# A change to a kernel

A Trainium2 kernel in raw Bass. Each change is traced through the code before it is run; then its result is given, and at the end why.

## The inputs

From the reference program:

~~~python
kernel_name = 'mk_gnn_preln_d2_gnn_r8_6b447d'
~~~

The reference program's inputs, by name, type and shape:

~~~text
x: float32 [1250, 512]
src: int32 [40000]
dst: int32 [40000]
edge_type_32: int32 [40000]
edge_weight1: float32 [40000, 1]
L0_gnn_bases: float32 [8, 512, 512]
L0_gnn_w_comp: float32 [32, 8]
L0_gnn_h_bias: float32 [512]
L1_gnn_W: float32 [512, 512]
L1_gnn_b: float32 [512]
~~~

## The kernel

This version passes the check below. Parts that the changes do not touch are left out, as marked.

~~~python
import concourse.bass as bass
from concourse import mybir
from contextlib import ExitStack
import math
def gnn_kernel(nc, x, src, dst, etype, ew, bases, w_comp, h_bias, W1, b1, out):
    f32, bf16, f16 = mybir.dt.float32, mybir.dt.bfloat16, mybir.dt.float16
    i32, u32, u16 = mybir.dt.int32, mybir.dt.uint32, mybir.dt.uint16
    ALU = mybir.AluOpType
    ACT = mybir.ActivationFunctionType
    AX = mybir.AxisListType
    P = 128
    N, D = x.shape
    E = src.shape[0]
    R, NB = w_comp.shape
    FT = D // P
    NT = -(-N // P)
    XROWS = [min(P, N - P * i) for i in range(NT)]
    EP, EC = 125, E // 125
    assert EP * EC == E
    ECUT = [(0, 112), (112, EP)]
    PAD_DST = float(1 << 20)
    EPS = 1e-5
    HUP = 2.0 ** 11
    ZDOWN = 2.0 ** -27
    FAC = 4096.0
    TN = 64
    HA = NT // 2
    NTI = 2 * NT
    PORDER = [5, 4, 6, 9, 3, 7, 2, 8, 1, 0]
    PAIR = [(2 * p, NTI - 1 - 2 * p) for p in range(NT)]
    PAIR_OF = [t // 2 if t % 2 == 0 else (NTI - 1 - t) // 2 for t in range(NTI)]
    TORDER = [t for p in PORDER for t in sorted(PAIR[p])]
    TROWS = [min(TN, N - TN * t) for t in range(NTI)]
    ROWS = [TN + TROWS[b] for a, b in PAIR]
    assert all(TROWS[a] == TN for a, b in PAIR)
    COL = [0] * NT
    for n, i in enumerate(sorted(range(NT), key=lambda i: -ROWS[i])):
        COL[i] = P * n
    def tile_col(t):
        return COL[PAIR_OF[t]] + TN * (t % 2)
    def halves(i):
        return [(TN * t, TROWS[t], TN * (t % 2)) for t in PAIR[i]]
    def share(i):
        lo, hi = (math.sqrt(min(TN * k, N) / N) for k in (i, i + 1))
        return hi - lo
    SLOTS = [-(-int(E * share(i) + 2.0 * math.sqrt(E * share(i) * (1 - share(i)))) // P) for i in TORDER]
    WIN = [min(TN, 3 + math.ceil(1.2 * P * 2 * math.sqrt(N * min(TN * (i + 1), N)) / E)) for i in TORDER]
    S0 = [sum(SLOTS[:r]) for r in range(NTI)]
    SL = sum(SLOTS)
    LAST = [S0[r] + SLOTS[r] - 1 for r in range(NTI)]
    TILE_AT = [r for r in range(NTI) for _ in range(SLOTS[r])]
    C0 = -(-SL // P)
    SLP = C0 * P
    REP = 14
    WMAX = max(WIN)
    UN = 8
    ROW = 2 * D + P
    BQ = 4
    BATCHES = [(s, min(BQ, S0[r] + SLOTS[r] - s), r) for r in range(NTI) for s in range(S0[r], S0[r] + SLOTS[r], BQ)]
    BATCH_AT = [n for n, (s, k, r) in enumerate(BATCHES) for _ in range(k)]
    SRING = 3
    WPACK, WBITS, WLOAD = 4, 6, 6
    assert TN <= 1 << WBITS
    VB = 8
    VN = SLP // VB
    NVAL = -(-SL // VB)
    VEARLY = 3
    FOUR = P // R
    SPG = VB // FOUR
    TRING = 3
    TAHEAD = 8
    SLV = NVAL * VB
    CE, LNA = 24, 4
    assert VB * VEARLY <= CE
    QL = NT - 1
    EARLY_I = [QL - 1 if e < 3 else QL for e in range(QL)]
    EITEMS = [(e, q, t) for e in range(QL - 1) for q in range(EARLY_I[e]) for t in range(2)]
    EKEPT = [(QL - 1, q, t) for q in range(EARLY_I[QL - 1]) for t in range(2)]
    TAIL = [PORDER[QL - 1], PORDER[QL]] + PORDER[0:QL - 1]
    H0 = S0[NTI - 2]
    HC = SL - H0
    HK = 13
    NHIST = -(-HC // HK)
    rec_d = nc.dram_tensor("edge_records", [E + P, 4], f32, kind="Internal").ap()
    tab0_d = nc.dram_tensor("rows_layer0", [N, ROW], f16, kind="Internal").ap()
    xbase_d = nc.dram_tensor("x_base", [N, D], f32, kind="Internal").ap()
    x1_d = nc.dram_tensor("x_layer1", [N, D], f32, kind="Internal").ap()
    types_d = nc.dram_tensor("types_by_slot", [SLP, P], bf16, kind="Internal").ap()
    cext_d = nc.dram_tensor("counts_any_order", [2, P, NT * N], f16, kind="Internal").ap()
    ctx = ExitStack()
    with ctx:
        def sb(name, shape, dt):
            return ctx.enter_context(nc.sbuf_tensor(name, shape, dt))
        def sem(name):
            return ctx.enter_context(nc.semaphore(name))
        room_b = sb("room_b", [P, (NB + 2) * FT * D], f32)
        base_in = room_b[:, :].rearrange("p (n f o) -> p n f o", f=FT, o=D)
        base_hl = room_b[:, 0:NB * FT * D].bitcast(f16).rearrange("p (n s f o) -> p n s f o", s=2, f=FT, o=D)
        zt0 = sb("zt0", [P, FT * NB * P], f32)
        zt_words = [zt0[:, :], room_b[:, NB * FT * D:(NB + 2) * FT * D]]
        zt = [z.bitcast(f16).rearrange("p (s f b n) -> p s f b n", s=2, f=FT, b=NB) for z in zt_words]
        gath = sb("gath", [P, UN, ROW], f16)
# ... lines 103 to 105 left out
        C = room_c[:, :].bitcast(f16).rearrange("p (a d) -> p a d", a=NT)
# ... lines 107 to 148 left out
        SQ_EW, SQ_WC, SQ_W, SQ_B, SQ_BASE, NSQ = 0, 1, 2, 3, 4, 4 + NB
# ... lines 150 to 153 left out
        SC_V, SC_W, SC_U, SC_BASE, NSC = range(5)
# ... lines 155 to 160 left out
        def carve(words, at=0):
            state = [at]
            def take(dt, n):
                a = state[0]
                state[0] += n if dt in (f32, i32, u32) else -(-n // 2)
                assert state[0] <= words.shape[1], (state[0], words.shape)
                return words[:, a:state[0]].bitcast(dt)
            return take
# ... lines 169 to 171 left out
        TZ = 5
# ... lines 173 to 212 left out
        NSAME = SL - REP
# ... lines 214 to 224 left out
        PS = ctx.enter_context(nc.psum_tensor("PS", [P, 8, D], f32))
        CB, PB, MB, PB2 = 4, 5, 6, 7
        PBANK = [(PB, PB2)[q % 2] for q in range(NT)]
        def table_of(i):
            return table_z[0:XROWS[i], i, :, :] if i < TZ else table_c[0:XROWS[i], i - TZ, :, :]
        def zbank(f):
            return PS[:, f, :].rearrange("p (b n) -> p b n", n=TN)
        NV = 20
        STEPS = [[] for _ in range(SL + NV)]
        PROD = [[] for _ in range(SL + NV)]
        EARLY = [[] for _ in range(SL + NV)]
        NM = 3 * NB * FT
        SQ_SETUP, SC_AT, WT_AT = 4, [7, 36], 40
        BS_AT = [9, 11, 13, 15, 17, 19, 21, 23]
        SQ_AT = [0, 0, 0, 1, 34]
# ... lines 240 to 256 left out
        HIST_AT = 150
# ... lines 258 to 261 left out
        DEG_AT = LAST[NTI - 3] + 4
        STEPS[DEG_AT].append(("deg", 0))
        def place_products():
            GATHER, LAND, FREE, READY, RESERVE, FIRST = 5.8, 12.0, 14.0, 15.0, 14, 26
            def edge_units(s):
                return 12 * (NB * WIN[TILE_AT[s]] / D + 0.02) + 0.4
# ... lines 268 to 351 left out
        VEND = max(s for s, ss in enumerate(STEPS) if ss or PROD[s]) + 1
        SHARED = []
# ... lines 354 to 434 left out
        s_hb = sem("s_hb")
        s_x1 = sem("s_x1")
        s_x1_out = [sem("s_x1_out0"), sem("s_x1_out1")]
        s_bn = sem("s_bn")
# ... lines 439 to 446 left out
        s_u = sem("s_u")
        s_ub = sem("s_ub")
        s_histoh = sem("s_histoh")
        s_hist = sem("s_hist")
        s_histd = sem("s_histd")
        s_gpart = sem("s_gpart")
        s_evac = sem("s_evac")
        s_sum = sem("s_sum")
        s_degsum = sem("s_degsum")
        s_sqrt = sem("s_sqrt")
        s_dis = sem("s_dis")
        s_uhi = sem("s_uhi")
        s_uev = sem("s_uev")
        s_back = sem("s_back")
        s_cext = sem("s_cext")
        s_fin = sem("s_fin")
        s_relu = sem("s_relu")
        s_res = sem("s_res")
        s_out = sem("s_out")
        s_any_m = sem("s_any_m")
        s_any_v = sem("s_any_v")
        s_any_g = sem("s_any_g")
        s_any_sel = sem("s_any_sel")
        s_any_z = sem("s_any_z")
        s_any_zc = sem("s_any_zc")
        s_any_p = sem("s_any_p")
        s_any_msg = sem("s_any_msg")
        s_any_oh = sem("s_any_oh")
        s_any_x = sem("s_any_x")
        s_any_xa = sem("s_any_xa")
        s_any_c = sem("s_any_c")
        s_any_ca = sem("s_any_ca")
        s_any_xi = sem("s_any_xi")
        s_any_fin = sem("s_any_fin")
        s_any_out = sem("s_any_out")
        s_any_zero = sem("s_any_zero")
        block = ctx.enter_context(nc.Block())
        def shared_free(eng, use):
            n = SHARED.index(use)
            kind, k = SHARED[n - 1] if n else ("first", 0)
            if kind == "look":
                eng.wait_ge(s_vsum, k + 1)
            elif kind == "turn":
                eng.wait_ge(s_hlo, k + 1)
            elif kind == "proj":
                eng.wait_ge(s_ub, k + 1)
            elif kind == "wt":
                eng.wait_ge(s_wlo, k + 1)
            elif kind == "hist":
                eng.wait_ge(s_histd, k + 1)
            elif kind == "largest":
                eng.wait_ge(s_sqd, k + 1)
            else:
                eng.wait_ge(s_sqread, k + 1)
        def u_full(q):
            return u_t[:, q + 1, :] if q + 1 < NT else h_t[:, :]
        def u_part(q, s):
            return u_t[:, q, :].bitcast(f16)[:, D * s:D * (s + 1)]
        def begun_row(e):
            return zt_words[0][:, D * e:D * (e + 1)]
        def begun_bank(e):
            return PB2 if e % 2 else PB
        take_n = carve(u_t[:, :, :].rearrange("p t d -> p (t d)"), (NT - 3) * D)
        hist_u, hist_i, hist_s, hist_p, hist_1, hist_2 = (take_n(u32 if k == 0 else f32, HC) for k in range(6))
        hist_m = hist_s
        oh_h = carve(u_t[:, :, :].rearrange("p t d -> p (t d)"), (NT - 2) * D)(bf16, HK * (P + NT)).rearrange(
            "p (k c) -> p k c", k=HK)
        def out_tmp(i):
            return room_b[:, D * (i % 8):D * (i % 8 + 1)]
        cext = room_b[:, FT * NB * D // 4:FT * NB * D // 4 + NT * N].bitcast(f16).rearrange(
            "p (s a d) -> p s a d", s=2, a=NT)
        any_take = carve(gath_flat.bitcast(f32), ROW // 2)
        any_d = any_take(f32, NT * P)[0:EP, :].rearrange("p (a d) -> p a d", d=P)
        any_s = any_take(f32, NT * P)[0:EP, :].rearrange("p (a d) -> p a d", d=P)
        any_sel = any_take(f32, NB * TN)[0:EP, :].rearrange("p (b n) -> p b n", n=TN)
        any_h = val[:, :, :].rearrange("p t b -> p (t b)")[0:EP, 0:D]
        any_msg = val[:, :, :].rearrange("p t b -> p (t b)")[0:EP, D:2 * D]
        any_zt = zt_words[0].rearrange("p (f b n) -> p f b n", f=FT, b=NB)
        any_x = u_t
        any_c = room_c[:, :].bitcast(u16).rearrange("p (a d) -> p a d", a=NT)
        any_stage = gath_flat.bitcast(f32)[:, ROW // 2:ROW // 2 + N // 2].bitcast(f16)
# ... lines 528 to 535 left out
        x_row = h_t
        def final(i):
            q = PORDER.index(i)
            return gath_flat.bitcast(f32)[:, D * q:D * (q + 1)] if q < QL else x1_t[:, QL % 2, :]
        FBANK = [PB, 0, 1, 2, 3, CB, MB, PB2, PB, 0]
        @block.sync
        def _(sp):
# ... lines 543 to 548 left out
            def load_base(n):
                sp.dma_start(base_in[:, n + 2, :, :], bases[n, :, :].rearrange("(f p) o -> p f o", p=P)).then_inc(s_bin[n], 16)
# ... lines 551 to 559 left out
            def load_types(v):
                if v:
                    sp.wait_ge(s_oht, v - TRING + 1 if v >= TAHEAD + TRING else 1)
                for t in range(FOUR):
                    s = VB * v + SPG * t
                    sp.dma_start(types[R * t:R * (t + 1), v % TRING, :],
                                 types_d[s:s + SPG, :].rearrange("(p j) e -> p (j e)", p=1).to_broadcast([R, SPG * P])).then_inc(
                                     s_types[v % TRING], 16)
# ... lines 568 to 606 left out
            def load_x(q):
                for d, n, p in halves(PORDER[q]):
                    sp.dma_start(x1_t[p:p + n, q % 2, :], xbase_d[d:d + n, :]).then_inc(s_xb[q % 2], 16)
            sp.wait_ge(s_tab0, 16 * (NT + 3))
# ... lines 611 to 617 left out
            def keep_x1(q):
                sp.wait_ge(s_x1, q + 1)
                for d, n, p in halves(PORDER[q]):
                    sp.dma_start(x1_d[d:d + n, :], x1_t[p:p + n, q % 2, :]).then_inc(s_x1_out[q % 2], 16)
                if q + 2 < NT:
                    sp.wait_ge(s_x1_out[q % 2], 32 * (q // 2 + 1))
                    sp.wait_ge(s_stat1, q + 1)
                    sp.wait_ge(s_h1, q + 1)
                    load_x(q + 2)
            for s in range(VEND):
                for kind, k in STEPS[s]:
                    if kind == "types" and TAHEAD + TRING <= k + TRING < NVAL:
                        load_types(k + TRING)
                    elif kind == "x1" and k < NT - 1:
                        keep_x1(k)
            for k in range(2):
                sp.wait_ge(s_x1_out[k], 32 * len(range(k, NT - 1, 2)))
            sp.wait_ge(s_used, SL)
            for i in TAIL:
                if i != PORDER[QL]:
                    for d, n, p in halves(i):
                        sp.dma_start(final(i)[p:p + n, :], x1_d[d:d + n, :]).then_inc(s_back, 16)
            sp.wait_ge(s_prod, NT)
            with sp.If(any_order > 0):
                for k in range(2):
                    sp.dma_start(cext[:, k, :, :].rearrange("p a d -> p (a d)"), cext_d[k, :, :]).then_inc(s_cext, 16)
            for t, i in enumerate(TAIL):
                sp.wait_ge(s_res, t + 1)
                for d, n, p in halves(i):
                    sp.dma_start(out[d:d + n, :], final(i)[p:p + n, :]).then_inc(s_out, 16)
            sp.wait_ge(s_out, 32 * NT)
        @block.gpsimd
        def _(pool):
            g = nc.gpsimd
            g.iota(iota_i, pattern=[[1, P]], base=0, channel_multiplier=0).then_inc(s_iota, 1)
            g.iota(part_i, pattern=[[0, 1]], base=0, channel_multiplier=1).then_inc(s_iota, 1)
            g.memset(past, 0.0).then_inc(s_iota, 1)
            pool.wait_ge(s_iota, 3)
            g.memset(past[:, 1:2], PAD_DST).then_inc(s_rec, 1)
            for r, i in enumerate(TORDER):
                before = TORDER[r - 1] if r else None
                g.memset(start_v[:, r:r + 1], float(S0[r]))
                g.memset(d_base[:, r:r + 1], float(TN * i - (TN * before if r else 0)))
                g.memset(d_win[:, r:r + 1], float(WIN[r] - (WIN[r - 1] if r else 0)))
            for r in range(NTI):
                last = g.memset(win_c[:, S0[r]:S0[r] + SLOTS[r] if r + 1 < NTI else SLV], float(WIN[r]))
            last.then_inc(s_iota, 1)
            for r in range(NTI):
                if SLOTS[r] > 1:
                    g.memset(gap_max[:, S0[r]:LAST[r]], float(WIN[r]))
            for r in range(NTI):
                last = g.memset(gap_max[:, LAST[r]:LAST[r] + 1], float(WIN[r] - TN if r + 1 < NTI else TN - TROWS[TORDER[r]]))
            last.then_inc(s_gap, 1)
            pool.wait_ge(s_rec_out, 48)
            pool.wait_ge(s_offs, 1)
            for c in range(C0):
                pool.indirect_dma_start(
                    out=padr[:, c, :, :].rearrange("p e k -> p (e k)"), out_offset=None, in_=rec_d[:, :],
                    in_offset=bass.IndirectOffsetOnAxis(ap=offs[:, c:c + 1], axis=0)).then_inc(s_padr, 16)
            for i in range(NT):
                pool.wait_ge(s_h0hi, i + 1)
                t = table_of(i)
                g.tensor_tensor(t[:, 1, :], x_in[0:XROWS[i], i, :], t[:, 0, :], ALU.subtract).then_inc(s_h0lo_pool, 1)
            pool.wait_ge(s_tab0, 16 * (NT + 3))
            pool.wait_ge(s_flag, 1)
            any_order = pool.value_load(flag[0:1, 0:1], min_val=0, max_val=1)
            with pool.If(any_order > 0):
                with pool.Fori(0, EC) as j:
                    pool.wait_ge(s_any_v, j * 8 + 5)
                    pool.nop(nofuse=True)
                    pool.indirect_dma_start(
                        out=gath[0:EP, 0, :], out_offset=None, in_=tab0_d[:, :],
                        in_offset=bass.IndirectOffsetOnAxis(ap=any_src[:, 0:1], axis=0)).then_inc(s_any_g, 16)
                    pool.indirect_dma_start(
                        out=any_wc[:, :], out_offset=None, in_=w_comp[:, :],
                        in_offset=bass.IndirectOffsetOnAxis(ap=any_typ[:, 0:1], axis=0)).then_inc(s_any_g, 16)
                    pool.wait_ge(s_any_g, (j + 1) * 32)
                pool.wait_ge(s_any_out, 96 * NT)
            def gather(s):
                if s >= UN:
                    pool.wait_ge(s_used, s - UN + 1)
                pool.indirect_dma_start(
                    out=gath[:, s % UN, :], out_offset=None, in_=tab0_d[:, :],
                    in_offset=bass.IndirectOffsetOnAxis(ap=srcs[:, s:s + 1], axis=0)).then_inc(s_gathered[s % UN], 16)
            pool.wait_ge(s_srcs, 1)
            for s in range(SL):
                if s == 5:
                    pool.wait_ge(s_cols, 1)
                gather(s)
        @block.scalar
        def _(act):
            a = nc.scalar
            for lo, hi in ECUT:
                act.dma_start(e_src[lo:hi, :], src.rearrange("(p c) -> p c", p=EP)[lo:hi, :]).then_inc(s_edges, 16)
            for lo, hi in ECUT:
                act.dma_start(e_wt[lo:hi, :], ew.rearrange("(p c) k -> p (c k)", p=EP)[lo:hi, :]).then_inc(s_edges, 16)
            act.wait_ge(s_fill, 1)
            for lo, hi in ((0, 112), (112, EP - 1)):
                act.dma_start(e_nxt[lo:hi, :],
                              dst[1 + EC * lo:1 + EC * hi].rearrange("(p c) -> p c", c=EC)).then_inc(s_enxt, 16)
            act.dma_start(e_nxt[EP - 1:EP, 0:EC - 1], dst[1 + (EP - 1) * EC:E].rearrange("(p c) -> p c", p=1)).then_inc(s_enxt, 16)
            act.wait_ge(s_edst, 32)
# ... lines 720 to 730 left out
            def spread0(n, lo, hi):
                act.wait_ge(s_stat0, n)
                a.activation(rstd[:, lo:hi], mv[:, lo:hi, 1], ACT.Sqrt, bias=eps0_t[:, :], scale=HUP ** -2).then_inc(s_sd0, 1)
            def high(i):
                act.wait_ge(s_h0, i + 1)
                a.copy(table_of(i)[:, 0, :], x_in[0:XROWS[i], i, :]).then_inc(s_h0hi, 1)
            def normal0(i):
                r = XROWS[i]
                a.activation(x_in[0:r, i, :], x_in[0:r, i, :], ACT.Relu, bias=nmr[0:r, i:i + 1],
                             scale=rstd[0:r, i:i + 1]).then_inc(s_h0, 1)
                if i:
                    high(i - 1)
# ... lines 743 to 758 left out
            def val_hi(v):
                act.wait_ge(s_valf, v + 1)
                a.copy(val_parts[:, VB * v:VB * (v + 1), :, 1].rearrange("p (t j) b -> p j t b", j=SPG),
                       val_f[:, v % 2, :, :].rearrange("p (j t) b -> p j t b", j=SPG)).then_inc(s_valhi, 1)
            def clear(bank, done):
                a.copy(PS[:, bank, :], zeros[:, 0:1].to_broadcast([P, D])).then_inc(done, 1)
            def squares_of(n):
                if n < NB:
                    act.wait_ge(s_bin[n], 16)
                    t, k = base_in[:, n + 2, :, :].rearrange("p f o -> p (f o)"), SQ_BASE + n
                else:
                    act.wait_ge(s_win, 16)
                    t, k = w_in.rearrange("p c i -> p (c i)"), SQ_W
                if n == NB:
                    act.wait_ge(s_sqt, 2)
                if n:
                    act.wait_ge(s_sqb, n)
                a.activation(junk, t, ACT.Square, accum_out=sq[:, k:k + 1]).then_inc(s_sqb, 1)
# ... lines 777 to 821 left out
            def split_base(n):
                if n == 0:
                    act.wait_ge(s_scaled, 2)
                if n >= 2:
                    act.wait_ge(s_blo, n - 1)
                a.activation(base_hl[:, n, 0, :, :], base_in[:, n + 2, :, :], ACT.Copy,
                             scale=scale[:, SC_BASE:SC_BASE + 1]).then_inc(s_bhi, 1)
            def split_w(f):
                if f == 0:
                    act.wait_ge(s_scaled, 3)
                act.wait_ge(s_wtr, f + 1)
                a.activation(w1t[:, 0, f, :], PS[:, MB, :], ACT.Copy, scale=scale[:, SC_W:SC_W + 1]).then_inc(s_whi, 1)
            def normalise(q):
                r = ROWS[PORDER[q]]
                act.wait_ge(s_stat1, q + 1)
                a.activation(rstd[0:r, q:q + 1], mv[0:r, q, 1:2], ACT.Sqrt, bias=eps_t[0:r, :]).then_inc(s_sd1, 1)
                act.wait_ge(s_nmr1, q + 1)
                if q:
                    act.wait_ge(s_htr, q)
                a.activation(h_t[0:r, :], x1_t[0:r, q % 2, :], ACT.Relu, bias=nmr[0:r, q:q + 1],
                             scale=rstd[0:r, q:q + 1]).then_inc(s_h1, 1)
            def turned(q):
                r = ROWS[PORDER[q]]
                act.wait_ge(s_htr, q + 1)
                if q:
                    act.wait_ge(s_u, q)
                a.copy(hT_t[:, 0, :, 0:r], PS[:, MB, :].rearrange("p (f n) -> p f n", f=FT)[:, :, 0:r]).then_inc(s_hhi, 1)
            def scaled_u(q):
                i = PORDER[q]
                r = ROWS[i]
                if q == 0:
                    act.wait_ge(s_dis, 1)
                else:
                    act.wait_ge(s_uev, q)
                act.wait_ge(s_ub, q + 1)
                a.activation(u_part(q, 0)[0:r, :], u_full(q)[0:r, :], ACT.Copy, scale=dis_up[0:r, i:i + 1]).then_inc(s_uhi, 1)
            def evacuate(e):
                j = PORDER[e]
                r = ROWS[j]
                if e == 0:
                    act.wait_ge(s_prod, QL)
                act.wait_ge(s_gpart, e + 1)
                a.activation(begun_row(e)[0:r, :], PS[0:r, begun_bank(e), :], ACT.Copy, scale=deg_p[0:r, j:j + 1]).then_inc(s_evac, 1)
            for s in range(VEND):
                for kind, k in STEPS[s]:
# ... lines 867 to 874 left out
                    elif kind == "wt":
                        split_w(k)
                    elif kind == "x1":
                        normalise(k)
                    elif kind == "turn":
                        turned(k)
                    elif kind == "deg":
                        act.wait_ge(s_degsum, 1)
                        a.activation(deg_p[:, :], deg[:, :], ACT.Sqrt).then_inc(s_sqrt, 1)
                    elif kind == "usplit":
                        scaled_u(k)
                    elif kind == "evac":
                        evacuate(k)
            turned(NT - 1)
            scaled_u(NT - 1)
            for t, j in enumerate(TAIL[0:2]):
                r = ROWS[j]
                act.wait_ge(s_fin, t + 1)
                a.activation(out_tmp(t)[0:r, :], PS[0:r, FBANK[t], :], ACT.Relu, scale=deg_p[0:r, j:j + 1]).then_inc(s_relu, 1)
        @block.vector
        def _(dve):
            v = nc.vector
            chain = [0]
            def link(ins):
                ins.then_inc(s_link, 1)
                chain[0] += 1
                dve.wait_ge(s_link, chain[0])
            v.memset(e_nxt, 1 << 20).then_inc(s_fill, 1)
            v.memset(ones[:, :], 1.0)
            v.memset(eps_t[:, :], EPS)
            v.memset(eps0_t[:, :], EPS * HUP ** -2)
            v.memset(zeros[:, :], 0.0)
# ... lines 907 to 913 left out
            for s in range(2):
                for h in range(2):
                    there = slice(TN * h, TN * (h + 1))
                    v.tensor_scalar(ident_fac[there, s, :], iota_f[there, :], part_f[there, :], 1.0 if s == h else FAC,
                                    ALU.is_equal, ALU.mult).then_inc(s_ident_fac, 1)
            v.tensor_scalar(iota_n, iota_f[:, 0:HA * WMAX + 1], 1.0, None, ALU.add)
            dve.wait_ge(s_edst, 32)
            link(v.tensor_scalar(t_i, e_dst, TN.bit_length() - 1, None, ALU.logical_shift_right))
            link(v.tensor_copy(ga, t_i))
            for r, i in enumerate(TORDER):
                v.tensor_scalar(oh_lt[:, r, :], ga, float(i), None, ALU.is_lt).then_inc(s_ohlt, 1)
            dve.wait_ge(s_iota, 4)
# ... lines 926 to 934 left out
            def moments0(i):
                r = XROWS[i]
                dve.wait_ge(s_xin[i], 16)
                link(v.bn_stats(stats[0:r, :], x_in[0:r, i, :]))
                link(v.bn_aggr(mv[0:r, i, :], stats[0:r, :]))
# ... lines 940 to 952 left out
            def spread0(n, lo, hi):
                dve.wait_ge(s_sd0, n)
                link(v.reciprocal(rstd[:, lo:hi], rstd[:, lo:hi]))
                v.scalar_tensor_tensor(nmr[:, lo:hi], mv[:, lo:hi, 0], -1.0, rstd[:, lo:hi], ALU.mult, ALU.mult).then_inc(s_nmr0, 1)
# ... lines 957 to 963 left out
            dve.wait_ge(s_wc, 64)
            v.tensor_reduce(sq[:, SQ_WC:SQ_WC + 1], wc, AX.X, ALU.max, apply_absolute_value=True).then_inc(s_sq0, 1)
            spread0(2, LNA, NT)
            def columns_max(n):
                dve.wait_ge(s_sqt, n + 1)
                link(v.tensor_reduce(sq_max[0:NSQ, :], PS[0:NSQ, MB, 0:P], AX.X, ALU.max))
                v.tensor_scalar(sq_diag[0:NSQ, :], ident[0:NSQ, 0:NSQ], sq_max[0:NSQ, :], None, ALU.mult).then_inc(s_sqd, 1)
            def columns_read(n):
                dve.wait_ge(s_sqall, n + 1)
                v.tensor_copy(sq_all[:, :], PS[:, MB, 0:NSQ]).then_inc(s_sqread, 1)
                dve.wait_ge(s_sqread, n + 1)
            def powers(lo, hi):
                bd, he, sc, us = (t[:, lo:hi] for t in (bound, half_e, scale_i, unscale_i))
                link(v.tensor_scalar(bd, bd, 1e-36, 1e36, ALU.max, ALU.min))
                link(v.tensor_scalar(he, bd.bitcast(i32), 23, None, ALU.logical_shift_right))
                link(v.tensor_scalar(he, he, 3.0, None, ALU.add))
                link(v.tensor_scalar(he, he, 1, None, ALU.logical_shift_right))
                v.tensor_scalar(sc, he, -1.0, 127.0 + 79.0, ALU.mult, ALU.add)
                link(v.tensor_scalar(us, he, 127.0 - 79.0, None, ALU.add))
                v.tensor_scalar(sc, sc, 23, None, ALU.logical_shift_left)
                link(v.tensor_scalar(us, us, 23, None, ALU.logical_shift_left))
            HH = 1.001 * D
# ... lines 986 to 1034 left out
            def code_tiles(lo, hi, u, t, s):
                link(v.tensor_scalar(u, srcs[:, lo:hi], P.bit_length() - 1, None, ALU.logical_shift_right))
                link(v.tensor_copy(t, u))
                link(v.tensor_scalar(u, srcs[:, lo:hi], TN.bit_length() - 1, 1, ALU.logical_shift_right, ALU.bitwise_and))
                link(v.tensor_copy(s, u))
                link(v.tensor_scalar(s, s, -2.0, 1.0, ALU.mult, ALU.add))
                h = u.bitcast(f32)
                link(v.tensor_scalar(h, t, HA - 0.5, -float(HA), ALU.is_gt, ALU.mult))
                link(v.scalar_tensor_tensor(t, t, -float(HA // 2), h, ALU.add, ALU.add))
                link(v.tensor_tensor(t, t, s, ALU.mult))
            def code_columns(lo, hi, t):
                for r in range(NTI):
                    a, b = max(lo, S0[r]), min(hi, S0[r] + SLOTS[r] if r + 1 < NTI else SLV)
                    if a < b:
                        last = v.tensor_scalar(t[:, a - lo:b - lo], t[:, a - lo:b - lo], float(HA // 2), float(WIN[r]),
                                               ALU.add, ALU.mult)
                link(last)
                link(v.scalar_tensor_tensor(t, dloc[:, lo:hi], 0.0, t, ALU.is_gt, ALU.mult))
                v.tensor_tensor(code[:, lo:hi], t, dloc[:, lo:hi], ALU.add).then_inc(s_cols, 1)
# ... lines 1054 to 1074 left out
            def values_full(k):
                dve.wait_ge(s_look, k + 1)
                if k >= 2:
                    dve.wait_ge(s_val, k - 1)
                v.reduce_sum(val_f[:, k % 2, :, :].rearrange("p (j t) b -> p j (t b)", t=4),
                             PS[:, MB, 0:3 * VB * NB].rearrange("p (j s c) -> p j c s", s=3, c=4 * NB), AX.X).then_inc(s_vsum, 1)
                dve.wait_ge(s_vsum, k + 1)
                full = val_f[:, k % 2, :, :].rearrange("p (j t) b -> p j t b", j=SPG)
                v.tensor_tensor(full, full, wtT[:, VB * k:VB * (k + 1)].rearrange("p (t j) -> p j t", j=SPG).unsqueeze(3).to_broadcast(
                    [P, SPG, FOUR, NB]), ALU.mult).then_inc(s_valf, 1)
            def values_low(k):
                hi, lo = (val_parts[:, VB * k:VB * (k + 1), :, s].rearrange("p (t j) b -> p j t b", j=SPG) for s in (1, 0))
                dve.wait_ge(s_valhi, k + 1)
                v.tensor_tensor(lo, val_f[:, k % 2, :, :].rearrange("p (j t) b -> p j t b", j=SPG), hi,
                                ALU.subtract).then_inc(s_val, 1)
# ... lines 1090 to 1140 left out
                    def column(t):
                        return t[:, bass.ds(j, 1)]
# ... lines 1143 to 1190 left out
            def flush(r):
                i, q, h = TORDER[r], r // 2, TORDER[r] % 2
                for f in range(FT):
                    hi, lo = (zt[q % 2][:, s, f, :, TN * h:TN * (h + 1)] for s in range(2))
                    dve.wait_ge(s_hi, FT * r + f + 1)
                    v.scalar_tensor_tensor(lo, zbank(f), ZDOWN, hi, ALU.mult, ALU.subtract).then_inc(s_lo, 1)
                if r:
                    dve.wait_ge(s_cst, 2 * r)
                v.tensor_copy(c_i[:, 0, :], PS[:, CB, 0:HA * TN]).then_inc(s_ci, 1)
                dve.wait_ge(s_ci, r + 1)
                v.tensor_scalar(c_i[:, 1, :], c_i[:, 0, :], int(FAC).bit_length() - 1, None, ALU.logical_shift_right)
                v.tensor_scalar(c_i[:, 0, :], c_i[:, 0, :], int(FAC) - 1, None, ALU.bitwise_and).then_inc(s_cand, 1)
# ... lines 1203 to 1217 left out
            def scales_base():
                columns_read(1)
                link(v.tensor_reduce(bound[:, SC_BASE:SC_BASE + 1], sq_all[:, SQ_BASE:SQ_BASE + NB], AX.X, ALU.max))
                powers(SC_BASE, SC_BASE + 1)
                v.tensor_scalar(unscale_x[:, :], unscale[:, SC_V:SC_V + 1], unscale[:, SC_BASE:SC_BASE + 1],
                                1.0 / (HUP * ZDOWN), ALU.mult, ALU.mult).then_inc(s_scaled, 1)
                dve.wait_ge(s_scaled, 2)
            def scales_w():
                columns_read(2)
                v.tensor_copy(bound[:, SC_W:SC_W + 1], sq_all[:, SQ_W:SQ_W + 1])
                link(v.scalar_tensor_tensor(bound[:, SC_U:SC_U + 1], sq_all[:, SQ_W:SQ_W + 1], HH, sq_all[:, SQ_B:SQ_B + 1],
                                            ALU.mult, ALU.add))
                link(v.tensor_scalar(bound[:, SC_U:SC_U + 1], bound[:, SC_U:SC_U + 1], 2.0, None, ALU.mult))
                powers(SC_W, SC_U + 1)
                v.memset(sq_max[:, :], 0.0).then_inc(s_scaled, 1)
            def split_base(n):
                dve.wait_ge(s_bhi, n + 1)
                v.scalar_tensor_tensor(base_hl[:, n, 1, :, :], base_in[:, n + 2, :, :], scale[:, SC_BASE:SC_BASE + 1],
                                       base_hl[:, n, 0, :, :], ALU.mult, ALU.subtract).then_inc(s_blo, 1)
            def split_w(f):
                dve.wait_ge(s_whi, f + 1)
                v.scalar_tensor_tensor(w1t[:, 1, f, :], PS[:, MB, :], scale[:, SC_W:SC_W + 1], w1t[:, 0, f, :],
                                       ALU.mult, ALU.subtract).then_inc(s_wlo, 1)
            def layer1(q):
# ... lines 1242 to 1244 left out
                if q == 0:
                    dve.wait_ge(s_bias, 32)
                v.tensor_tensor(x1, x1, hb_t[0:r, :], ALU.add).then_inc(s_hb, 1)
                dve.wait_ge(s_hb, q + 1)
                dve.wait_ge(s_prod, q + 1)
                v.scalar_tensor_tensor(x1, PS[0:r, PBANK[q], :], unscale_x[0:r, :], x1, ALU.mult, ALU.add).then_inc(s_x1, 1)
                dve.wait_ge(s_x1, q + 1)
                v.bn_stats(stats[0:r, :], x1).then_inc(s_bn, 1)
                dve.wait_ge(s_bn, q + 1)
                v.bn_aggr(mv[0:r, q, :], stats[0:r, :]).then_inc(s_stat1, 1)
# ... lines 1255 to 1259 left out
            def turned(q):
                r = ROWS[PORDER[q]]
                hi, lo = (hT_t[:, s, :, 0:r] for s in range(2))
                dve.wait_ge(s_hhi, q + 1)
                v.tensor_tensor(lo, PS[:, MB, :].rearrange("p (f n) -> p f n", f=FT)[:, :, 0:r], hi,
                                ALU.subtract).then_inc(s_hlo, 1)
            def add_b(q):
                i = PORDER[q]
                r = ROWS[i]
                dve.wait_ge(s_u, q + 1)
                v.scalar_tensor_tensor(u_full(q)[0:r, :], PS[0:r, MB, :], unscale[0:r, SC_W:SC_W + 1], b1_t[0:r, :],
                                       ALU.mult, ALU.add).then_inc(s_ub, 1)
            def hist_prep():
                there = srcs[:, H0:SL]
# ... lines 1274 to 1286 left out
            def hist_ones(k):
                n = min(HK, HC - HK * k)
                for at, width, code_of in ((0, TN, hist_1), (TN, TN, hist_2), (P, NT, hist_p)):
                    last = v.tensor_tensor(oh_h[:, 0:n, at:at + width], iota_n[:, 0:width].unsqueeze(1).to_broadcast([P, n, width]),
                                           code_of[:, HK * k:HK * k + n].unsqueeze(2).to_broadcast([P, n, width]), ALU.is_equal)
                last.then_inc(s_histoh, 1)
            def hist_sum(k):
                dve.wait_ge(s_hist, k + 1)
                if k:
                    dve.wait_ge(s_histd, k)
                    v.tensor_tensor(deg_h[:, :], PS[:, MB, 0:NT], deg_h[:, :], ALU.add).then_inc(s_histd, 1)
                else:
                    v.tensor_copy(deg_h[:, :], PS[:, MB, 0:NT]).then_inc(s_histd, 1)
            def degrees():
                dve.wait_ge(s_deg, NTI - 2)
                dve.wait_ge(s_histd, NHIST)
                j = PORDER[QL]
                link(v.tensor_tensor(deg[:, :], deg[:, :], deg_h[:, :], ALU.add))
                link(v.tensor_scalar(deg[:, j:j + 1], deg[:, j:j + 1], 1.0, None, ALU.add))
                v.tensor_scalar(deg[:, :], deg[:, :], 1.0, None, ALU.max).then_inc(s_degsum, 1)
                dve.wait_ge(s_sqrt, 1)
                link(v.reciprocal(deg[:, :], deg_p[:, :]))
                v.tensor_scalar(dis_up[:, :], deg[:, :], scale[:, SC_U:SC_U + 1], None, ALU.mult)
                v.tensor_scalar(deg_p[:, :], deg[:, :], unscale[:, SC_U:SC_U + 1], None, ALU.mult).then_inc(s_dis, 1)
                dve.wait_ge(s_dis, 1)
            def scaled_u(q):
                i = PORDER[q]
                r = ROWS[i]
                dve.wait_ge(s_uhi, q + 1)
                v.scalar_tensor_tensor(u_part(q, 1)[0:r, :], u_full(q)[0:r, :], dis_up[0:r, i:i + 1], u_part(q, 0)[0:r, :],
                                       ALU.mult, ALU.subtract).then_inc(s_uev, 1)
            for s in range(VEND):
                while (sent < len(BATCHES) and BATCHES[sent][0] <= s + 8
                       and (sent < SRING or sum(BATCHES[sent - SRING][0:2]) - 1 <= s)):
                    dve.wait_ge(s_val, min(NVAL, (BATCHES[sent][0] + BATCHES[sent][1] - 1) // VB + 1))
                    select(sent)
                    sent += 1
                for kind, k in STEPS[s]:
# ... lines 1325 to 1346 left out
                    elif kind == "wt":
                        split_w(k)
                    elif kind == "x1":
                        layer1(k)
                    elif kind == "turn":
# ... lines 1352 to 1361 left out
                        degrees()
                    elif kind == "usplit":
                        scaled_u(k)
            turned(NT - 1)
            add_b(NT - 1)
            scaled_u(NT - 1)
            def add_begun(t):
                j = TAIL[t]
                r = ROWS[j]
                dve.wait_ge(s_fin, t + 1)
                v.scalar_tensor_tensor(out_tmp(t)[0:r, :], PS[0:r, FBANK[t], :], deg_p[0:r, j:j + 1], begun_row(t - 2)[0:r, :],
                                       ALU.mult, ALU.add).then_inc(s_sum, 1)
            def add_x1(t):
                j = TAIL[t]
                r = ROWS[j]
                x1 = final(j)[0:r, :]
                if t == 0:
                    dve.wait_ge(s_back, 32 * QL)
                if t < 2:
                    dve.wait_ge(s_relu, t + 1)
                    v.tensor_tensor(x1, out_tmp(t)[0:r, :], x1, ALU.add).then_inc(s_res, 1)
                else:
                    dve.wait_ge(s_sum, t - 1)
                    v.scalar_tensor_tensor(x1, out_tmp(t)[0:r, :], 0.0, x1, ALU.max, ALU.add).then_inc(s_res, 1)
            add_x1(0)
            add_x1(1)
            add_begun(2)
            for t in range(3, NT):
                add_begun(t)
                add_x1(t - 1)
            add_x1(NT - 1)
        @block.tensor
        def _(pe):
            mm, tr = nc.tensor.matmul, nc.tensor.transpose
            pe.wait_ge(s_ohlt, NTI)
            pe.wait_ge(s_ident, 1)
            for j in range(EC // 20):
                last = mm(PS[:, 0, 0:NTI * 20], ones_b[0:EP, :], oh_lt[:, :, 20 * j:20 * (j + 1)], start=(j == 0),
                          stop=(j == EC // 20 - 1))
            last.then_inc(s_cntmm, 1)
            def columns_of(n):
                tr(PS[0:NSQ, MB, 0:P], sq[:, :], ident[:, :]).then_inc(s_sqt, 1)
            def largest(n):
                pe.wait_ge(s_sqd, n + 1)
                mm(PS[:, MB, 0:NSQ], ones[0:NSQ, :], sq_diag[0:NSQ, :], start=True, stop=True).then_inc(s_sqall, 1)
# ... lines 1407 to 1422 left out
            def look(k):
                shared_free(pe, ("look", k))
                pe.wait_ge(s_oht, k + 1)
                for j in range(VB // 4):
                    last = mm(PS[:, MB, 12 * NB * j:12 * NB * (j + 1)], oh_t[:, k % 2, j, :],
                              wparts[:, :, :].rearrange("p s c -> p (s c)"), start=True, stop=True)
                last.then_inc(s_look, 1)
# ... lines 1430 to 1434 left out
            with pe.If(any_order > 0):
                for n in range(NB):
                    pe.wait_ge(s_bin[n], 16)
                with pe.Fori(0, EC) as j:
# ... lines 1439 to 1457 left out
                    for i in range(NT):
                        if i:
                            pe.wait_ge(s_any_xa, j * NT + i)
                            pe.nop(nofuse=True)
                        mm(PS[0:ROWS[i], MB, :], any_d[:, COL[i] // P, 0:ROWS[i]], any_msg, start=True, stop=True).then_inc(s_any_x, 1)
                    for i in range(NT):
                        if i:
# ... lines 1465 to 1477 left out
            def slot_windows(s):
                lo = s // WPACK
                k = min(WLOAD, LAST[TILE_AT[s]] // WPACK + 1 - lo)
                words = nc.values_load_multi_w_load_instructions(
                    slots[0:1, lo:lo + k], engines=bass.OrderedEngineSet([pe.engine]), min_val=0,
                    max_val=(1 << WPACK * WBITS) - 1, skip_runtime_bounds_check_because="a word of WPACK begins")[1]
                for n in range(WPACK * lo, min(WPACK * (lo + k), SL)):
                    begin = words[n // WPACK - lo] // (1 << WBITS * (n % WPACK)) % (1 << WBITS)
                    window[n] = begin.with_bounds(min_val=0, max_val=TN - WIN[TILE_AT[n]])
# ... lines 1487 to 1502 left out
                def between(j):
                    for fill, m in wide[sum(slack[:j]):sum(slack[:j + 1])]:
                        fill(*m)
# ... lines 1506 to 1519 left out
            def product(q, lo, hi):
                r = ROWS[PORDER[q]]
                if lo == 0:
                    pe.wait_ge(s_lo, FT * (2 * q + 2))
                    if q > 1:
                        pe.wait_ge(s_x1, q - 1)
                    if q == QL:
                        pe.wait_ge(s_evac, QL - 1)
                for m in range(lo, hi):
                    b, f, k = m // (3 * FT), m // 3 % FT, m % 3
# ... lines 1530 to 1535 left out
            def turn(q):
                r = ROWS[PORDER[q]]
                shared_free(pe, ("turn", q))
                pe.wait_ge(s_h1, q + 1)
                for f in range(FT):
                    last = tr(PS[:, MB, P * f:P * f + r], h_t[0:r, P * f:P * (f + 1)], ident[0:r, 0:r])
                last.then_inc(s_htr, 1)
            def project(q):
                r = ROWS[PORDER[q]]
                shared_free(pe, ("proj", q))
                pe.wait_ge(s_hlo, q + 1)
                if q == 0:
                    pe.wait_ge(s_wlo, FT)
                for f in range(FT):
                    for s, t in ((0, 0), (0, 1), (1, 0)):
                        last = mm(PS[0:r, MB, :], hT_t[:, s, f, 0:r], w1t[:, t, f, :],
                                  start=(f == s == t == 0), stop=(f == FT - 1 and s == 1))
                last.then_inc(s_u, 1)
            def turn_w(f):
                shared_free(pe, ("wt", f))
                for c in range(FT):
                    last = tr(PS[:, MB, P * c:P * (c + 1)], w_in[:, c, P * f:P * (f + 1)], ident[:, :])
                last.then_inc(s_wtr, 1)
            def histogram(k):
                n = min(HK, HC - HK * k)
                shared_free(pe, ("hist", k))
                pe.wait_ge(s_histoh, k + 1)
                for j in range(n):
                    last = mm(PS[:, MB, 0:NT], oh_h[:, j, 0:P], oh_h[:, j, P:P + NT], start=(j == 0), stop=(j == n - 1))
                last.then_inc(s_hist, 1)
            def spread(j, q, t, lhs, bank, first):
                r, i = ROWS[j], PORDER[q]
                there = C[0:ROWS[i], i, COL[j]:COL[j] + r] if lhs is C else cext[0:ROWS[i], lhs, i, COL[j]:COL[j] + r]
                return mm(PS[0:r, bank, :], there, u_part(q, t)[0:ROWS[i], :], start=first, stop=True, skip_group_check=not first)
            def begun(e, q, t):
                if q == t == 0:
                    if e == 0:
                        pe.wait_ge(s_own, NTI - 2)
                        pe.wait_ge(s_x1, QL)
                    elif e >= 2:
                        pe.wait_ge(s_evac, e - 1)
                if t == 0 and (e == 0 or (q == QL - 1 and EARLY_I[e - 1] < QL)):
                    pe.wait_ge(s_uev, q + 1)
                last = spread(PORDER[e], q, t, C, begun_bank(e), q == t == 0)
                if e < QL - 1 and (q, t) == (EARLY_I[e] - 1, 1):
                    last.then_inc(s_gpart, 1)
            slot_windows(0)
            wide = []
            for s in range(VEND):
# ... lines 1585 to 1609 left out
                for m in EARLY[s]:
                    if s + 1 < SL:
                        wide.append((begun, m))
                    else:
                        begun(*m)
                if s + 1 < SL and s + 1 not in window:
                    slot_windows(s + 1)
            pe.wait_ge(s_lo, FT * NTI)
            pe.wait_ge(s_ci, NTI)
            pe.wait_ge(s_own, NTI)
            for q in range(QL):
                for t in range(2):
                    spread(TAIL[1], q, t, C, FBANK[1], q == t == 0)
            turn(QL)
            late = [e for e in range(QL - 1) if EARLY_I[e] < QL]
            for e in late:
                for t in range(2):
                    spread(PORDER[e], QL - 1, t, C, FBANK[e + 2], t == 0)
            project(QL)
            for n, j in enumerate(TAIL):
                if n == 6:
                    pe.wait_ge(s_ub, NT)
                elif n == 7:
                    pe.wait_ge(s_x1, NT)
                elif n >= 8:
                    pe.wait_ge(s_relu, n - 7)
                if n == 0:
                    pe.wait_ge(s_uev, NT)
                spread(j, QL, 0, C, FBANK[n], n >= 2 and n - 2 not in late)
                with pe.If(any_order > 0):
                    pe.wait_ge(s_cext, 32)
                    for q in range(NT):
                        for t in range(2):
                            for k in range(2):
                                spread(j, q, t, k, FBANK[n], False)
                spread(j, QL, 1, C, FBANK[n], False).then_inc(s_fin, 1)
_INS = ['x', 'src', 'dst', 'edge_type_32', 'edge_weight1', 'L0_gnn_bases', 'L0_gnn_w_comp', 'L0_gnn_h_bias',
        'L1_gnn_W', 'L1_gnn_b']
def kernel(**inputs):
    import numpy as _np
    import concourse.bacc as _bacc
    from concourse import mybir as _mybir
    from concourse.bass_utils import run_bass_kernel_spmd as _run
    nc = _bacc.Bacc("TRN2", target_bir_lowering=False, num_devices=1)
    arrays, args = {}, []
    for name in _INS:
        a = _np.ascontiguousarray(inputs[name])
        arrays[f"in_{name}_dram"] = a
        args.append(nc.dram_tensor(f"in_{name}_dram", a.shape, _mybir.dt.from_np(a.dtype), kind="ExternalInput").ap())
    shape = inputs["x"].shape
    args.append(nc.dram_tensor("out_0_dram", shape, _mybir.dt.float32, kind="ExternalOutput").ap())
    gnn_kernel(nc, *args)
    r = _run(nc, [arrays], core_ids=[0])
    return r.results[0]["out_0_dram"]
~~~

## The check

Each version is built for the chip and then run in the instruction-level simulator with its race detector on. The run must end, and the outputs must be finite and agree with the reference within bounds. A version can fail by a data race, a semaphore race, a deadlock, NaN or inf, wrong values, a read of memory that it has not written, or a refusal by the build. The simulator fills memory that was never written with NaN and refuses most reads of bytes that still belong to an earlier tile. The race detector takes semaphore waits and drains, with what follows from them, as order. Queue order serves between TensorE's matmuls and transposes, except in the row-tile case below; on another engine it does not order a compute instruction's write after an earlier compute instruction's read, whatever the distance. It also counts as data races, when nothing orders them, two engines on one PSUM bank and 32-partition quadrant, reads included; two matmuls from different row tiles of one tiling mode into one bank and quadrant; and two Pool instructions in which different Q7 cores both read or both write the same 16 partitions, the cores being counted from each operand's start partition. A wait on an engine's compute instruction covers its earlier compute instructions. Most reads of SBUF or PSUM bytes last written under another tensor's name are refused, padding included.

## Change 1, to the kernel above

~~~diff
--- before.py
+++ after.py
@@ -77,6 +77,7 @@
     EITEMS = [(e, q, t) for e in range(QL - 1) for q in range(EARLY_I[e]) for t in range(2)]
     EKEPT = [(QL - 1, q, t) for q in range(EARLY_I[QL - 1]) for t in range(2)]
     TAIL = [PORDER[QL - 1], PORDER[QL]] + PORDER[0:QL - 1]
+    PTAIL = [0, 1, 3, 6]
     H0 = S0[NTI - 2]
     HC = SL - H0
     HK = 13
@@ -462,6 +463,7 @@
         s_fin = sem("s_fin")
         s_relu = sem("s_relu")
         s_res = sem("s_res")
+        s_resp = sem("s_resp")
         s_out = sem("s_out")
         s_any_m = sem("s_any_m")
         s_any_v = sem("s_any_v")
@@ -481,6 +483,13 @@
         s_any_out = sem("s_any_out")
         s_any_zero = sem("s_any_zero")
         block = ctx.enter_context(nc.Block())
+        def store(eng, t, half):
+            if t in PTAIL:
+                eng.wait_ge(s_resp, PTAIL.index(t) + 1)
+            else:
+                eng.wait_ge(s_res, t + 1 - sum(p < t for p in PTAIL))
+            d, n, p = halves(TAIL[t])[half]
+            eng.dma_start(out[d:d + n, :], final(TAIL[t])[p:p + n, :]).then_inc(s_out, 16)
         def shared_free(eng, use):
             n = SHARED.index(use)
             kind, k = SHARED[n - 1] if n else ("first", 0)
@@ -512,7 +521,7 @@
         oh_h = carve(u_t[:, :, :].rearrange("p t d -> p (t d)"), (NT - 2) * D)(bf16, HK * (P + NT)).rearrange(
             "p (k c) -> p k c", k=HK)
         def out_tmp(i):
-            return room_b[:, D * (i % 8):D * (i % 8 + 1)]
+            return room_b[:, D * (i if i < 8 else i + 26):D * ((i if i < 8 else i + 26) + 1)]
         cext = room_b[:, FT * NB * D // 4:FT * NB * D // 4 + NT * N].bitcast(f16).rearrange(
             "p (s a d) -> p s a d", s=2, a=NT)
         any_take = carve(gath_flat.bitcast(f32), ROW // 2)
@@ -641,10 +650,8 @@
             with sp.If(any_order > 0):
                 for k in range(2):
                     sp.dma_start(cext[:, k, :, :].rearrange("p a d -> p (a d)"), cext_d[k, :, :]).then_inc(s_cext, 16)
-            for t, i in enumerate(TAIL):
-                sp.wait_ge(s_res, t + 1)
-                for d, n, p in halves(i):
-                    sp.dma_start(out[d:d + n, :], final(i)[p:p + n, :]).then_inc(s_out, 16)
+            for t in range(NT):
+                store(sp, t, 0)
             sp.wait_ge(s_out, 32 * NT)
         @block.gpsimd
         def _(pool):
@@ -704,6 +711,11 @@
                 if s == 5:
                     pool.wait_ge(s_cols, 1)
                 gather(s)
+            pool.wait_ge(s_back, 32 * QL)
+            for n, t in enumerate(PTAIL):
+                x1 = final(TAIL[t])[0:ROWS[TAIL[t]], :]
+                pool.wait_ge(s_relu, n + 1)
+                g.tensor_tensor(x1, out_tmp(t)[0:ROWS[TAIL[t]], :], x1, ALU.add).then_inc(s_resp, 1)
         @block.scalar
         def _(act):
             a = nc.scalar
@@ -891,6 +903,16 @@
                 r = ROWS[j]
                 act.wait_ge(s_fin, t + 1)
                 a.activation(out_tmp(t)[0:r, :], PS[0:r, FBANK[t], :], ACT.Relu, scale=deg_p[0:r, j:j + 1]).then_inc(s_relu, 1)
+            sent = 0
+            for t in PTAIL[2:]:
+                while sent < t - 2:
+                    store(act, sent, 1)
+                    sent += 1
+                act.wait_ge(s_sum, t - 1)
+                there = out_tmp(t)[0:ROWS[TAIL[t]], :]
+                a.activation(there, there, ACT.Relu).then_inc(s_relu, 1)
+            for t in range(sent, NT):
+                store(act, t, 1)
         @block.vector
         def _(dve):
             v = nc.vector
@@ -1371,25 +1393,18 @@
                 dve.wait_ge(s_fin, t + 1)
                 v.scalar_tensor_tensor(out_tmp(t)[0:r, :], PS[0:r, FBANK[t], :], deg_p[0:r, j:j + 1], begun_row(t - 2)[0:r, :],
                                        ALU.mult, ALU.add).then_inc(s_sum, 1)
-            def add_x1(t):
+            def larger(t):
                 j = TAIL[t]
-                r = ROWS[j]
-                x1 = final(j)[0:r, :]
-                if t == 0:
-                    dve.wait_ge(s_back, 32 * QL)
-                if t < 2:
-                    dve.wait_ge(s_relu, t + 1)
-                    v.tensor_tensor(x1, out_tmp(t)[0:r, :], x1, ALU.add).then_inc(s_res, 1)
-                else:
-                    dve.wait_ge(s_sum, t - 1)
-                    v.scalar_tensor_tensor(x1, out_tmp(t)[0:r, :], 0.0, x1, ALU.max, ALU.add).then_inc(s_res, 1)
-            add_x1(0)
-            add_x1(1)
+                x1 = final(j)[0:ROWS[j], :]
+                dve.wait_ge(s_sum, t - 1)
+                v.scalar_tensor_tensor(x1, out_tmp(t)[0:ROWS[j], :], 0.0, x1, ALU.max, ALU.add).then_inc(s_res, 1)
+            dve.wait_ge(s_back, 32 * QL)
             add_begun(2)
             for t in range(3, NT):
                 add_begun(t)
-                add_x1(t - 1)
-            add_x1(NT - 1)
+                if t - 1 not in PTAIL:
+                    larger(t - 1)
+            larger(NT - 1)
         @block.tensor
         def _(pe):
             mm, tr = nc.tensor.matmul, nc.tensor.transpose
@@ -1626,23 +1641,29 @@
                 for t in range(2):
                     spread(PORDER[e], QL - 1, t, C, FBANK[e + 2], t == 0)
             project(QL)
-            for n, j in enumerate(TAIL):
-                if n == 6:
-                    pe.wait_ge(s_ub, NT)
-                elif n == 7:
-                    pe.wait_ge(s_x1, NT)
-                elif n >= 8:
-                    pe.wait_ge(s_relu, n - 7)
-                if n == 0:
-                    pe.wait_ge(s_uev, NT)
-                spread(j, QL, 0, C, FBANK[n], n >= 2 and n - 2 not in late)
+            for group in (range(0, 8), range(8, NT)):
+                for n in group:
+                    if n == 0:
+                        pe.wait_ge(s_uhi, NT)
+                    elif n == 6:
+                        pe.wait_ge(s_ub, NT)
+                    elif n == 7:
+                        pe.wait_ge(s_x1, NT)
+                    elif n >= 8:
+                        pe.wait_ge(s_relu, n - 7)
+                    spread(TAIL[n], QL, 0, C, FBANK[n], n >= 2 and n - 2 not in late)
                 with pe.If(any_order > 0):
                     pe.wait_ge(s_cext, 32)
-                    for q in range(NT):
-                        for t in range(2):
-                            for k in range(2):
-                                spread(j, q, t, k, FBANK[n], False)
-                spread(j, QL, 1, C, FBANK[n], False).then_inc(s_fin, 1)
+                    pe.wait_ge(s_uev, NT)
+                    for n in group:
+                        for q in range(NT):
+                            for t in range(2):
+                                for k in range(2):
+                                    spread(TAIL[n], q, t, k, FBANK[n], False)
+                if 0 in group:
+                    pe.wait_ge(s_uev, NT)
+                for n in group:
+                    spread(TAIL[n], QL, 1, C, FBANK[n], False).then_inc(s_fin, 1)
 _INS = ['x', 'src', 'dst', 'edge_type_32', 'edge_weight1', 'L0_gnn_bases', 'L0_gnn_w_comp', 'L0_gnn_h_bias',
         'L1_gnn_W', 'L1_gnn_b']
 def kernel(**inputs):
~~~

### Trace

**1. Hunks in order.**
- `PTAIL = [0, 1, 3, 6]` is a new list of tail positions; `s_resp` is a new semaphore.
- `store(eng, t, half)` waits on `s_resp` or `s_res`, then sends one half of `final(TAIL[t])` to `out`, adding 16 to `s_out`.
- `out_tmp(8)` and `out_tmp(9)` move from rows 0 and 1 of `room_b` to rows 34 and 35.
- Sync stores half 0 only.
- Pool gains four `tensor_tensor` adds (`s_back`, `s_relu` → `s_resp`).
- ACT gains in-place Relu for t = 3 and 6, and ten half-1 stores.
- DVE loses `add_x1`; `larger` covers the other six tiles; the `s_back` wait moves first.
- PE regroups the final `spread` calls into 0..7 and 8..9, and waits on `s_uhi` before the t=0 pass.

**2. Sizes.** `PORDER` has ten entries, so NT=10, NTI=20, QL=9. The eight-bank `PS` of 2 KiB banks with `[P, 8, D]` f32 gives D=512 and FT=4. `zbank` splits 512 by 64, so NB=8. `room_b` has (8+2)·4·512 = 20480 words. NTI=20 halves of 64 rows means N is 1217..1280.

**3. Does the moved scratch collide?** Row 34 starts at word 17408 and row 35 ends at 18432, within 20480. `cext` spans 4096 to 4096+10·N, at most 16896. Rows 0..7 end at 4096. There is no overlap with `cext`. Words 16384..20480 are `zt_words[1]`, read by PE in the odd products, the last being q=9. `add_begun(8)` writes only after `s_fin` reaches 9, and that matmul follows product 9 on PE. The Trainium skill's TensorE page states that matmuls start and complete in program order, so those reads are over. The flush writes of `zt[1]` precede them through `s_lo`. The tensor name remains `room_b`.

**4. PE group 0, operands.** With n=0, `pe.wait_ge(s_uhi, NT)` replaces `s_uev`. The t=0 pass reads `u_part(9, 0)`, f16 columns 0..511 of `u_t[:, 9, :]`. It is written by ACT `scaled_u(9)`, which increments `s_uhi` to 10. DVE is meanwhile writing `u_part(9, 1)`, columns 512..1023, which are disjoint bytes. The t=1 pass stands behind `if 0 in group: pe.wait_ge(s_uev, NT)`. The If body reads both parts for every q and has its own `pe.wait_ge(s_uev, NT)`. Group 1 inherits both waits on the same queue.

**5. PE group 0, banks.** `FBANK[0:8]` is 5,0,1,2,3,4,6,7: all distinct, so no start flag clears another open sum. Starts: n=0 and n=1 were begun earlier; late = [0,1,2] makes n=2,3,4 begun; n=5,6,7 start at t=0. Could another engine still be in a bank? MB (n=6) waits `s_ub` 10, after DVE's last read. PB2 (n=7) waits `s_x1` 10, after layer1's read. CB and banks 0..3 stand behind `s_lo`, `s_ci` and `s_own`, waited on before the first tail `spread`.

**6. PE group 1.** n=8 uses bank 5 and waits `s_relu` ≥ 1; n=9 uses bank 0 and waits ≥ 2. ACT's first two Relus read exactly `FBANK[0]`=5 and `FBANK[1]`=0. The new Relus come later on ACT, giving counts 3 and 4, so early counts keep their meaning. All of group 0's `s_fin` increments are issued before these waits, so the Relus can run. DVE reads bank `FBANK[t]` only after `s_fin` t+1, when PE is working on other banks. No bank meeting turns up.

**7. Counts of results.** DVE's `larger` runs for t = 2,4,5,7,8 in the loop, then 9: `s_res` 1..6. The formula `t + 1 - sum(p < t ...)` gives 1,2,3,4,5,6 for those. Pool gives `s_resp` 1,2,3,4 for 0,1,3,6, matching `index + 1`. Each semaphore has one producing engine. `s_out`: ten half 0 plus ten half 1 at 16 each is 320 = 32·NT; only the full total is waited on.

**8. Pool reads and writes.** t=0: `pool.wait_ge(s_back, 32 * QL)` is 288 = nine tiles × two halves × 16, so all reloads have landed. `s_relu` 1 covers `out_tmp(0)`. t=3 waits `s_relu` 3, t=6 waits 4, matching ACT's Relus. Operands are f32 in SBUF, starting at partition 0, so each core keeps its own 16 partitions; no PSUM operand appears. In-place output equals the second input with the same pattern.

**9. Tile t=1 on Pool.** `final(TAIL[1])` is `x1_t[:, 1, :]`, not reloaded. Does anything order layer1's write and its readers before the Pool write? `s_relu` 2 needs `s_fin` 2, issued after PE's `s_x1` ≥ 10 wait at n=7. The readers: `bn_stats` leads to `s_bn`, `s_stat1`, then ACT `normalise(9)`, `s_h1`, PE `turn(9)`, and on to `s_fin`. Both reads are therefore ordered before Pool. Older contents were stored under `s_x1_out` before the reload. This closes.

**10. ACT's additions.** `act.wait_ge(s_sum, t - 1)`: t=3 waits 2, and `add_begun(2)`, `(3)` give 1, 2. t=6 waits 5, given by `add_begun(6)`. The in-place Relu then has no DVE reader, because `if t - 1 not in PTAIL` skips 3 and 6. `out_tmp(3)` and `out_tmp(6)` are not rewritten afterwards. The stores are plain f32 copies on a queue that ACT already uses.

**11. Can the new waits form a cycle?** ACT: Relu 0, Relu 1, store 0 (`s_resp` 1), Relu 3, store 1 (2), store 2 (`s_res` 1), store 3 (`s_resp` 3), Relu 6, then stores 4..9. Store 3 needs Pool's third add, which needs Relu 3, already issued. Store 6 needs Relu 6, likewise issued. Pool needs `s_back`, which sync issues after `s_used`, before any store. DVE's early `s_back` wait depends on neither Pool's adds nor ACT stores. PE group 1 needs Relus 0 and 1 only, ahead of every ACT store. No cycle exists.

**12. Removed waits.** The DVE waits on `s_relu` went with its first two adds, and Pool carries them. `larger` keeps `s_sum` and follows the `s_back` wait. DVE's rows in `gath_flat` are separate 512-word rows from Pool's. `begun_row(t - 2)` for t up to 9 is row 7 of eight in `zt0`, ordered by PE's `s_evac` 8 before `s_fin`. `store` names `final` before its definition, but is called only inside later blocks.

**13. Left-out lines.** Parts of flush, product, layer1, own and place_products are not printed; the changed tail rests on semaphores whose producers mostly are. The semaphore total cannot be formed; growth is one.

**14. Weighing.** No fault was found. The riskiest new access is Pool's in-place add on `x1_t[:, 1, :]`, closed by `pool.wait_ge(s_relu, n + 1)` through PE's `pe.wait_ge(s_x1, NT)` ahead of the `s_fin` increments. Next is the early read of `u_part(9, 0)`, closed by `pe.wait_ge(s_uhi, NT)`. The forecast is that the version will pass.

Verdict before the run: it passes the check (chance of passing: 88 in 100).

### Result

The version passed the check. It also gave the right result on a Trainium2 chip.

## Why change 1 passed

A near version failed with a data race:

~~~text
RaceCondition: Single-core race (core 0)
WRITE(room_b) without proper synchronization with prior op READ(room_b) which is Pool instruction #478, but this WRITE is only synchronized with Pool instructions through #142.
Prior Instruction I-2099 :  PL TensorTensor wait:S[s_relu]>=1 out=[dt.float32@gath_set+4096:[[4608, 128], [1, 512]]] in=[dt.float32@room_b_set:[[20480, 128], [1, 512]], dt.float32@gath_set+4096:[[4608, 128], [1, 512]]] op=AluOpType.add  update:S[s_resp]++1
[cut]
~~~

From that version to this one:

~~~diff
--- before.py
+++ after.py
@@ -522,5 +522,5 @@
             "p (k c) -> p k c", k=HK)
         def out_tmp(i):
-            return room_b[:, D * (i % 8):D * (i % 8 + 1)]
+            return room_b[:, D * (i if i < 8 else i + 26):D * ((i if i < 8 else i + 26) + 1)]
         cext = room_b[:, FT * NB * D // 4:FT * NB * D // 4 + NT * N].bitcast(f16).rearrange(
             "p (s a d) -> p s a d", s=2, a=NT)
@@ -1655,4 +1655,5 @@
                 with pe.If(any_order > 0):
                     pe.wait_ge(s_cext, 32)
+                    pe.wait_ge(s_uev, NT)
                     for n in group:
                         for q in range(NT):
~~~

The easiest place to break is the scratch row whose reader changed engine. For t=0 and t=1 the reader of `out_tmp(t)` is now Pool's `g.tensor_tensor`. With the near version's `D * (i % 8)`, `add_begun(8)` and `add_begun(9)` on DVE write rows 0 and 1 again. DVE waits on `s_fin` there, never on `s_resp`. PE's `s_fin` follows ACT's `s_relu`, which says nothing about Pool having finished its read.

The message prints the Pool add waiting for `s_relu` >= 1. It reads `room_b` at offset 0 and writes `gath_set+4096`, which is 8·512, the row of `final(TAIL[0])`. The unnamed write is likely `add_begun(8)`. The new `out_tmp` line sends 8 and 9 to rows 34 and 35 (words 17408 to 18432), so no one rewrites a row that Pool reads.

The passing kernel had the modulo too. There DVE itself read rows 0 and 1, and `dve.wait_ge(s_sum, t - 1)` in `add_x1(2)` waited on `add_begun(2)`, issued after both reads. The rule comes from the message and the stated check: a wait on an engine's compute instruction covers its earlier compute instructions, and Pool's read needs an order of its own.

The trace in hindsight. The forecast was right. Step 3 comes nearest to deciding it: it shows that rows 34 and 35 miss `cext` (at most word 16896) and that PE's reads of the second `zt` area are over. It never says why the rows had to move. Step 10 asks about rewriting only for `out_tmp(3)` and `out_tmp(6)`, and step 12 notes the moved `s_relu` waits without asking what DVE's later writes do to Pool's rows of `room_b`. Step 14 ranks `x1_t[:, 1, :]` as the riskiest access, while the near run broke at row 0 of `room_b`. Steps 5 and 9 lean in part on left-out lines of own and layer1; the pass, with the right result on the chip, raises no objection to them.

To carry over. When the read of a reused scratch row moves to another engine, find each later write of that row and check that a wait or an explicit drain ahead of it covers the new reader's read, or that the row is no longer reused.
